# The three-part bf16 split of the first expert weights moves from GpSimd in the attention block to ScalarE and VectorE in the gates block

A Trainium2 kernel in raw Bass, reviewed for correctness before it was run.

## The reference

~~~python
import numpy as np
import jax
import jax.numpy as jnp
def _softmax(x, axis=-1):
    return jax.nn.softmax(x, axis=axis)
def _gelu(x):
    return jax.nn.gelu(x, approximate=True)
def _silu(x):
    return jax.nn.silu(x)
def _sigmoid(x):
    return jax.nn.sigmoid(x)
def _layernorm(x, axis=-1, eps=1e-05):
    m = jnp.mean(x, axis=axis, keepdims=True)
    v = jnp.var(x, axis=axis, keepdims=True)
    return (x - m) / jnp.sqrt(v + eps)
def _scatter_add(tgt, idx, src, axis=0):
    return tgt.at[idx].add(src)
def _segment_sum(src, seg, n):
    return jax.ops.segment_sum(src, seg, n)
kernel_name = 'mk_metaformer_d2_conv_nhwc256_r4_540b03'
def setup_inputs(seed: int=0):
    np.random.seed(seed)
    _w = jnp.asarray
    def _rec_inputs():
        import jax
        import jax.numpy as jnp
        _gk = jax.random.key(seed)
        x = -0.000125 + 0.9999 * jax.random.normal(jax.random.fold_in(_gk, 1), (8, 32, 32, 64), jnp.float32)
        return x
    x = _rec_inputs()
    def _L0_conv_setup():
        import jax, jax.numpy as jnp
        import numpy as np
        B, H, W, C = (8, 32, 32, 64)
        key = jax.random.key(seed)
        k1, k2 = jax.random.split(key)
        x = jax.random.normal(k1, (B, H, W, C), dtype=jnp.float32)
        gamma = jax.random.normal(k2, (), dtype=jnp.float32)
        return {'x': x, 'gamma': gamma}
    _L0_conv_all = _L0_conv_setup()
    _L0_conv_in = {k: v for k, v in _L0_conv_all.items() if k in ('gamma',)}
    del _L0_conv_all
    def _L0_ffn_setup():
        import jax, jax.numpy as jnp
        import numpy as np
        D_MODEL = 64
        N_EXPERTS = 16
        HIDDEN = 128
        SCALE = 0.02
        key = jax.random.key(seed)
        ks = jax.random.split(key, 5)
        x = jax.random.normal(ks[0], (4, 2048, D_MODEL), dtype=jnp.float32)
        gate_w = jax.random.normal(ks[1], (D_MODEL, N_EXPERTS), dtype=jnp.float32) * SCALE
        gate_b = jnp.zeros((N_EXPERTS,), dtype=jnp.float32)
        w1 = jax.random.normal(ks[2], (N_EXPERTS, D_MODEL, HIDDEN), dtype=jnp.float32) * SCALE
        w2 = jax.random.normal(ks[3], (N_EXPERTS, D_MODEL, HIDDEN), dtype=jnp.float32) * SCALE
        w3 = jax.random.normal(ks[4], (N_EXPERTS, HIDDEN, D_MODEL), dtype=jnp.float32) * SCALE
        return {'x': x, 'gate_w': gate_w, 'gate_b': gate_b, 'w1': w1, 'w2': w2, 'w3': w3}
    _L0_ffn_all = _L0_ffn_setup()
    _L0_ffn_in = {k: v for k, v in _L0_ffn_all.items() if k in ('gate_w', 'gate_b', 'w1', 'w2', 'w3')}
    del _L0_ffn_all
    def _L1_conv_setup():
        import jax, jax.numpy as jnp
        import numpy as np
        H_CONST = 1.0
        def binarize(w, H=H_CONST):
            return jnp.where(w >= 0, H, -H).astype(w.dtype)
        key = jax.random.key(seed)
        k1, k2 = jax.random.split(key)
        x = jax.random.normal(k1, (32, 56, 56, 64), dtype=jnp.float32)
        kernel = jax.random.normal(k2, (3, 3, 64, 64), dtype=jnp.float32) * 0.05
        return {'x': x, 'kernel': kernel}
    _L1_conv_all = _L1_conv_setup()
    _L1_conv_in = {k: v for k, v in _L1_conv_all.items() if k in ('kernel',)}
    del _L1_conv_all
    def _L1_ffn_setup():
        import jax, jax.numpy as jnp
        import numpy as np
        B, N, D = (16, 1024, 64)
        NUM_EXPERTS, TOP_K, HEADS = (4, 2, 4)
        N_EDGES = 262144
        LN_EPS = 1e-05
        def _layernorm(x, g, b):
            mu = x.mean(-1, keepdims=True)
            var = ((x - mu) ** 2).mean(-1, keepdims=True)
            return (x - mu) * jax.lax.rsqrt(var + LN_EPS) * g + b
        def _forward(x, edge_index, W_gat, att_src, att_dst, b_gat, ln_gamma, ln_beta, W1, b1, W2, b2):
            Bc, Nc, Dc = x.shape
            M = Bc * Nc
            x_flat = x.reshape(M, Dc)
            h = (x_flat @ W_gat).reshape(M, HEADS, NUM_EXPERTS)
            loops = jnp.arange(M, dtype=edge_index.dtype)
            src = jnp.concatenate([edge_index[0], loops])
            dst = jnp.concatenate([edge_index[1], loops])
            a_src = (h * att_src).sum(-1)
            a_dst = (h * att_dst).sum(-1)
            e = jax.nn.leaky_relu(a_src[src] + a_dst[dst], negative_slope=0.2)
            e_max = jax.ops.segment_max(e, dst, num_segments=M)
            ee = jnp.exp(e - e_max[dst])
            denom = jax.ops.segment_sum(ee, dst, num_segments=M)
            alpha = ee / (denom[dst] + 1e-16)
            msg = h[src] * alpha[:, :, None]
            agg = jax.ops.segment_sum(msg, dst, num_segments=M).reshape(M, HEADS * NUM_EXPERTS) + b_gat
            scores = _layernorm(agg, ln_gamma, ln_beta).reshape(M, HEADS, NUM_EXPERTS).mean(1)
            scores = scores.reshape(Bc, Nc, NUM_EXPERTS)
            topk_s, topk_i = jax.lax.top_k(scores, TOP_K)
            w = jax.nn.softmax(topk_s, axis=-1)
            out = jnp.zeros_like(x)
            for ei in range(NUM_EXPERTS):
                g = jnp.where(topk_i == ei, w, 0.0).sum(-1)
                hh = jax.nn.gelu(x @ W1[ei] + b1[ei], approximate=False)
                out = out + g[..., None] * (hh @ W2[ei] + b2[ei])
            return out
        key = jax.random.key(seed)
        ks = jax.random.split(key, 8)
        s = 0.05
        return {'x': jax.random.normal(ks[0], (B, N, D), jnp.float32), 'W_gat': jax.random.normal(ks[1], (D, HEADS * NUM_EXPERTS), jnp.float32) * s, 'att_src': jax.random.normal(ks[2], (HEADS, NUM_EXPERTS), jnp.float32) * s, 'att_dst': jax.random.normal(ks[3], (HEADS, NUM_EXPERTS), jnp.float32) * s, 'b_gat': jnp.zeros((HEADS * NUM_EXPERTS,), jnp.float32), 'ln_gamma': jnp.ones((HEADS * NUM_EXPERTS,), jnp.float32), 'ln_beta': jnp.zeros((HEADS * NUM_EXPERTS,), jnp.float32), 'W1': jax.random.normal(ks[4], (NUM_EXPERTS, D, 2 * D), jnp.float32) * s, 'b1': jnp.zeros((NUM_EXPERTS, 2 * D), jnp.float32), 'W2': jax.random.normal(ks[5], (NUM_EXPERTS, 2 * D, D), jnp.float32) * s, 'b2': jnp.zeros((NUM_EXPERTS, D), jnp.float32), 'edge_index': jax.random.randint(ks[6], (2, N_EDGES), 0, B * N, jnp.int32)}
    _L1_ffn_all = _L1_ffn_setup()
    _L1_ffn_in = {k: v for k, v in _L1_ffn_all.items() if k in ('W_gat', 'att_src', 'att_dst', 'b_gat', 'ln_gamma', 'ln_beta', 'W1', 'b1', 'W2', 'b2', 'edge_index')}
    del _L1_ffn_all
    return {'x': x, 'L0_conv_gamma': _L0_conv_in['gamma'], 'L0_ffn_gate_w': _L0_ffn_in['gate_w'], 'L0_ffn_gate_b': _L0_ffn_in['gate_b'], 'L0_ffn_w1': _L0_ffn_in['w1'], 'L0_ffn_w2': _L0_ffn_in['w2'], 'L0_ffn_w3': _L0_ffn_in['w3'], 'L1_conv_kernel': _L1_conv_in['kernel'], 'L1_ffn_W_gat': _L1_ffn_in['W_gat'], 'L1_ffn_att_src': _L1_ffn_in['att_src'], 'L1_ffn_att_dst': _L1_ffn_in['att_dst'], 'L1_ffn_b_gat': _L1_ffn_in['b_gat'], 'L1_ffn_ln_gamma': _L1_ffn_in['ln_gamma'], 'L1_ffn_ln_beta': _L1_ffn_in['ln_beta'], 'L1_ffn_W1': _L1_ffn_in['W1'], 'L1_ffn_b1': _L1_ffn_in['b1'], 'L1_ffn_W2': _L1_ffn_in['W2'], 'L1_ffn_b2': _L1_ffn_in['b2'], 'L1_ffn_edge_index': _L1_ffn_in['edge_index']}
def reference(x, L0_conv_gamma, L0_ffn_gate_w, L0_ffn_gate_b, L0_ffn_w1, L0_ffn_w2, L0_ffn_w3, L1_conv_kernel, L1_ffn_W_gat, L1_ffn_att_src, L1_ffn_att_dst, L1_ffn_b_gat, L1_ffn_ln_gamma, L1_ffn_ln_beta, L1_ffn_W1, L1_ffn_b1, L1_ffn_W2, L1_ffn_b2, L1_ffn_edge_index):
    import jax
    import jax.numpy as jnp
    def _L0_conv_ref(x, gamma):
        import jax, jax.numpy as jnp
        import numpy as np
        B, H, W, C = (8, 32, 32, 64)
        xp = jnp.transpose(x, (0, 3, 2, 1))
        b, c, w, h = xp.shape
        p = xp.reshape(b, c, w * h)
        q = jnp.swapaxes(p, 1, 2)
        s = jnp.einsum('bcn,bnd->bcd', p, q)
        m = jax.nn.softmax(s, axis=-1)
        n = jnp.einsum('bnc,bcd->bnd', q, m)
        n_new = jnp.swapaxes(n, 1, 2).reshape(b, c, w, h)
        out = gamma * n_new + xp
        return jnp.transpose(out, (0, 3, 2, 1))
    def _L0_ffn_ref(x, gate_w, gate_b, w1, w2, w3):
        import jax, jax.numpy as jnp
        import numpy as np
        D_MODEL = 64
        N_EXPERTS = 16
        HIDDEN = 128
        SCALE = 0.02
        n_experts = w1.shape[0]
        logits = jnp.einsum('bsd,de->bse', x, gate_w) + gate_b
        probs = jax.nn.softmax(logits, axis=-1)
        top_probs, top_idx = jax.lax.top_k(probs, 2)
        top_probs = top_probs / jnp.sum(top_probs, axis=-1, keepdims=True)
        dispatch = jnp.sum(jax.nn.one_hot(top_idx, n_experts, dtype=x.dtype) * top_probs[..., None], axis=-2)
        h1 = jnp.einsum('bsd,edh->bseh', x, w1)
        h2 = jnp.einsum('bsd,edh->bseh', x, w2)
        hidden = jax.nn.silu(h1) * h2
        expert_out = jnp.einsum('bseh,eho->bseo', hidden, w3)
        return jnp.einsum('bseo,bse->bso', expert_out, dispatch)
    def _L1_conv_ref(x, kernel):
        import jax, jax.numpy as jnp
        import numpy as np
        H_CONST = 1.0
        def binarize(w, H=H_CONST):
            return jnp.where(w >= 0, H, -H).astype(w.dtype)
        Wb = binarize(kernel)
        out = jax.lax.conv_general_dilated(x, Wb, window_strides=(1, 1), padding='SAME', dimension_numbers=('NHWC', 'HWIO', 'NHWC'))
        return out
    def _L1_ffn_ref(x, W_gat, att_src, att_dst, b_gat, ln_gamma, ln_beta, W1, b1, W2, b2, edge_index):
        import jax, jax.numpy as jnp
        import numpy as np
        B, N, D = (16, 1024, 64)
        NUM_EXPERTS, TOP_K, HEADS = (4, 2, 4)
        N_EDGES = 262144
        LN_EPS = 1e-05
        def _layernorm(x, g, b):
            mu = x.mean(-1, keepdims=True)
            var = ((x - mu) ** 2).mean(-1, keepdims=True)
            return (x - mu) * jax.lax.rsqrt(var + LN_EPS) * g + b
        def _forward(x, edge_index, W_gat, att_src, att_dst, b_gat, ln_gamma, ln_beta, W1, b1, W2, b2):
            Bc, Nc, Dc = x.shape
            M = Bc * Nc
            x_flat = x.reshape(M, Dc)
            h = (x_flat @ W_gat).reshape(M, HEADS, NUM_EXPERTS)
            loops = jnp.arange(M, dtype=edge_index.dtype)
            src = jnp.concatenate([edge_index[0], loops])
            dst = jnp.concatenate([edge_index[1], loops])
            a_src = (h * att_src).sum(-1)
            a_dst = (h * att_dst).sum(-1)
            e = jax.nn.leaky_relu(a_src[src] + a_dst[dst], negative_slope=0.2)
            e_max = jax.ops.segment_max(e, dst, num_segments=M)
            ee = jnp.exp(e - e_max[dst])
            denom = jax.ops.segment_sum(ee, dst, num_segments=M)
            alpha = ee / (denom[dst] + 1e-16)
            msg = h[src] * alpha[:, :, None]
            agg = jax.ops.segment_sum(msg, dst, num_segments=M).reshape(M, HEADS * NUM_EXPERTS) + b_gat
            scores = _layernorm(agg, ln_gamma, ln_beta).reshape(M, HEADS, NUM_EXPERTS).mean(1)
            scores = scores.reshape(Bc, Nc, NUM_EXPERTS)
            topk_s, topk_i = jax.lax.top_k(scores, TOP_K)
            w = jax.nn.softmax(topk_s, axis=-1)
            out = jnp.zeros_like(x)
            for ei in range(NUM_EXPERTS):
                g = jnp.where(topk_i == ei, w, 0.0).sum(-1)
                hh = jax.nn.gelu(x @ W1[ei] + b1[ei], approximate=False)
                out = out + g[..., None] * (hh @ W2[ei] + b2[ei])
            return out
        return _forward(x, edge_index, W_gat, att_src, att_dst, b_gat, ln_gamma, ln_beta, W1, b1, W2, b2)
    def _gn(v, G=32, eps=1e-05):
        B_, H_, W_, C_ = v.shape
        g = v.reshape(B_, H_, W_, G, C_ // G)
        m = jnp.mean(g, axis=(1, 2, 4), keepdims=True)
        s = jnp.var(g, axis=(1, 2, 4), keepdims=True)
        return ((g - m) / jnp.sqrt(s + eps)).reshape(v.shape)
    def _ln_c(v, eps=1e-06):
        m = jnp.mean(v, axis=-1, keepdims=True)
        s = jnp.var(v, axis=-1, keepdims=True)
        return (v - m) / jnp.sqrt(s + eps)
    def _ln_t(v, eps=1e-05):
        m = jnp.mean(v, axis=-1, keepdims=True)
        s = jnp.var(v, axis=-1, keepdims=True)
        return (v - m) / jnp.sqrt(s + eps)
    def _to_tokens(v):
        B_, H_, W_, C_ = v.shape
        return v.reshape(B_, H_ * W_, C_)
    def _from_tokens(t, like):
        return t.reshape(like.shape)
    x = x + _L0_conv_ref(_ln_c(x), L0_conv_gamma)
    t = _to_tokens(x)
    t = t + _L0_ffn_ref(_ln_t(t), L0_ffn_gate_w, L0_ffn_gate_b, L0_ffn_w1, L0_ffn_w2, L0_ffn_w3)
    x = _from_tokens(t, x)
    x = x + _L1_conv_ref(_ln_c(x), L1_conv_kernel)
    t = _to_tokens(x)
    t = t + _L1_ffn_ref(_ln_t(t), L1_ffn_W_gat, L1_ffn_att_src, L1_ffn_att_dst, L1_ffn_b_gat, L1_ffn_ln_gamma, L1_ffn_ln_beta, L1_ffn_W1, L1_ffn_b1, L1_ffn_W2, L1_ffn_b2, L1_ffn_edge_index)
    x = _from_tokens(t, x)
    return x
_drawn_inputs = setup_inputs
def setup_inputs(seed=0):
    import zlib
    import numpy as np
    out = dict(_drawn_inputs(seed))
    spreads = {'L0_ffn_gate_b': (0.0, 0.8),
     'L1_ffn_b_gat': (0.0, 0.8),
     'L1_ffn_ln_gamma': (1.0, 0.6),
     'L1_ffn_ln_beta': (0.0, 0.8),
     'L1_ffn_b1': (0.0, 0.8),
     'L1_ffn_b2': (0.0, 2.0)}
    factors = {'L0_ffn_gate_w': 8.0,
     'L0_ffn_w1': 8.0,
     'L0_ffn_w2': 8.0,
     'L0_ffn_w3': 8.0,
     'L1_ffn_W_gat': 8.0,
     'L1_ffn_att_src': 8.0,
     'L1_ffn_att_dst': 8.0,
     'L1_ffn_W1': 8.0,
     'L1_ffn_W2': 8.0}
    for name, (base, spread) in spreads.items():
        noise = np.random.default_rng([zlib.crc32(name.encode()), seed]).standard_normal(out[name].shape)
        drawn = base * np.exp(spread * noise) if base else spread * noise
        out[name] = jnp.asarray(drawn.astype(out[name].dtype))
    for name, factor in factors.items():
        out[name] = (out[name] * factor).astype(out[name].dtype)
    return out
~~~

## The kernel before

This version passed the check below.

Parts that the change does not touch are left out, as marked.

~~~python
from contextlib import ExitStack
import concourse.bass as bass
from concourse import mybir
F32 = mybir.dt.float32
BF16 = mybir.dt.bfloat16
I32 = mybir.dt.int32
U32 = mybir.dt.uint32
ALU = mybir.AluOpType
ACT = mybir.ActivationFunctionType
X = mybir.AxisListType.X
P = 128
B, HW_, C = 8, 1024, 64
N = B * HW_
T = N // P
E = 262144
EC = E // P
SRC_BITS = 13
KEY_ONE = 1 << 28
FIELDS = 1 << 15
BLK = 64
ROW = 24
HEADS, NE = 4, 4
Q = HEADS * (NE + 1)
FAR = -3.0e38
NONE = -1.0e30
class Steps:
    def __init__(self, engine, sem):
        self.engine, self.sem, self.n = engine, sem, 0
# ... lines 29 to 35 left out
class Arena:
    def __init__(self, nc, ctx, phase):
        self.nc, self.ctx, self.phase = nc, ctx, phase
    def sb(self, name, shape, dt=F32):
        return self.ctx.enter_context(self.nc.sbuf_tensor(f"{self.phase}_{name}", shape, dt))
    def ps(self, name, shape):
        return self.ctx.enter_context(self.nc.psum_tensor(f"{self.phase}_{name}", shape, F32))
    def sem(self, name):
        return self.nc.alloc_semaphore(f"{self.phase}_{name}")
# ... lines 45 to 49 left out
def constants(nc, edge_index, ident, p_sign, keys, zeros, x, x_sb, x_in):
    with ExitStack() as ctx:
# ... lines 52 to 60 left out
        block = ctx.enter_context(nc.Block())
        @block.gpsimd
        def _(pool):
            st = Steps(pool, made)
            st.link(pool.memset(ident[:, :], 0.0))
            st.link(pool.affine_select(out=ident[:, :], in_=ident[:, :], compare_op=ALU.not_equal, fill=1.0,
# ... lines 67 to 70 left out
        def _(dve):
            dve.wait_ge(made, 3)
            st = Steps(dve, signs)
            st.link(dve.tensor_scalar(part[:, :], part[:, :], 1, None, ALU.bitwise_and))
            st.link(dve.tensor_copy(bit[:, :], part[:, :]))
            st.mark(dve.tensor_scalar(p_sign[:, 0:1], bit[:, :], -2.0, 1.0, ALU.mult, ALU.add))
            st.link(dve.tensor_scalar(p_sign[:, 1:2], bit[:, :], 2.0, -1.0, ALU.mult, ALU.add))
            st = Steps(dve, steps)
            dve.wait_ge(loaded, 32)
            st.mark(dve.tensor_scalar(src_i[:, :], src_i[:, :], float(N - 1), None, ALU.min))
# ... lines 81 to 98 left out
class Sort:
    ROUND = 4 * P
    ROUNDS = EC // ROUND
    STAGES = range(12, 19)
# ... lines 103 to 110 left out
    def start(self, dve):
        self.st = Steps(dve, self.steps)
    def halves(self, buf, j):
        v = self.keys[buf][:, :].rearrange("p (b h d) -> p b h d", h=2, d=1 << j)
# ... lines 115 to 125 left out
    def exchange_first(self, dve, half, j, to, last=False):
# ... lines 127 to 139 left out
        if half == 1:
            self.cur = to
    def early(self, dve, count=1):
        for _ in range(count):
            if self.stage < self.STAGES[0]:
# ... lines 145 to 186 left out
    def copy_round(self, act, bank, stage, back, r):
        act.wait_ge(self.turned, (stage * 2 + back) * self.ROUNDS + r + 1)
        act.activation(self.keys[1][:, r * self.ROUND:(r + 1) * self.ROUND], bank, ACT.Copy).then_inc(self.copied, 1)
def gather(pool, to, rows, index, done, bound=None):
    where = bass.IndirectOffsetOnAxis(ap=index, axis=0)
# ... lines 192 to 195 left out
class Search:
    L = 64
    def __init__(self, nc, a, name, base, before, keys_dram, pivots_dram, ends_dram, ends_f, starts_f,
                 less, found=None):
        L = self.L
# ... lines 201 to 230 left out
    def count(self, dve, n):
        L, less, counts, at = self.L, self.less, self.counts, self.at
        if n == 0:
            self.st = Steps(dve, self.steps)
        st = self.st
        if n == 0:
# ... lines 237 to 329 left out
def two_weights(dve, st, a, name, out, tops, masks, gap, gap_exp, gap_ready, exp_ready, nth=0):
    G, K = out.shape[1], out.shape[2]
    w = [a.sb(name + f"_w{n}", [P, G]) for n in range(2)]
    dve.tensor_tensor(gap[:, :], tops[1][:, :], tops[0][:, :], ALU.subtract).then_inc(gap_ready, 1)
    dve.wait_ge(exp_ready, nth + 1)
    st.link(dve.tensor_scalar(w[1][:, :], gap_exp[:, :], 1.0, None, ALU.add))
# ... lines 336 to 339 left out
    st.link(dve.tensor_tensor(out, masks[0][:, :, :], masks[1][:, :, :], ALU.add))
TB = T // B
EARLY_TILES = 20
def split_rows(dve, st, y, rough, parts, ready):
    for n in (1, 0):
        st.link(dve.tensor_copy(rough[:, :, :], y[:, :, :]))
        st.mark(dve.tensor_copy(parts[:, :, n, :], rough[:, :, :]))
        st.link(dve.tensor_tensor(y[:, :, :], y[:, :, :], rough[:, :, :], ALU.subtract))
    dve.tensor_copy(parts[:, :, 2, :], y[:, :, :]).then_inc(ready, 1)
def split_weights(dve, st, w, remainder, same, cross):
    st.link(dve.tensor_copy(same[0], w))
    st.link(dve.tensor_copy(cross[C:2 * C], w[C:2 * C]))
    st.link(dve.tensor_tensor(remainder, w, same[0], ALU.subtract))
    st.link(dve.tensor_copy(same[1], remainder))
    st.link(dve.tensor_tensor(cross[0:C], remainder[0:C], same[1][0:C], ALU.subtract))
class SplitWeights:
    def __init__(self, a, w1, w2):
        self.sources = (w1, w2)
        self.K, self.H = w1.shape[0], w1.shape[2]
        width = self.K * self.H
        self.w = [a.sb(f"w{n}", [P, width]) for n in range(2)]
        self.left = a.sb("left", [P, width])
        self.ws = [[a.sb(f"w{m}_part{n}", [P, width], BF16) for n in range(3)] for m in range(2)]
        self.loaded = a.sem("weights_in")
        self.parted = a.sem("weights_split")
    def load(self, act):
        for n, source in enumerate(self.sources):
            for half in range(2):
                act.dma_start(self.w[n][half * C:(half + 1) * C, :].rearrange("c (e h) -> c e h", e=self.K),
                              source.rearrange("e c h -> c e h")).then_inc(self.loaded, 16)
    def split(self, pool):
        pool.wait_ge(self.loaded, 64)
        st = Steps(pool, self.parted)
        for w, parts in zip(self.w, self.ws):
            split_weights(pool, st, w[:, :], self.left[:, :], [parts[0][:, :], parts[1][:, :]], parts[2][:, :])
def attention(nc, gamma, x_sb, x_in, stacks, ident, sort, weights):
    with ExitStack() as ctx:
        a = Arena(nc, ctx, "attention")
        y = a.sb("y", [P, TB, C])
        y1 = a.sb("y1", [P, TB, C])
        parts = a.sb("parts", [P, TB, 3, C])
        rough = a.sb("rough", [P, TB, C], BF16)
        aT = a.sb("aT", [C, TB * P])
        gam = a.sb("gam", [P, 1])
        top = a.sb("top", [C, 1])
        probs = a.sb("probs", [C, C])
        total = a.sb("total", [C, 1])
        part = a.sb("part", [C, 1])
        gram = a.ps("gram", [C, 512])
        mix = a.ps("mix", [P, TB * C])
        turned = a.ps("turned", [C, TB * P])
        turned1 = [a.ps(f"turned1_{n}", [P, TB * P]) for n in range(2)]
        n0 = Norm(a, "n0", TB, C, 1e-6)
        n1 = Norm(a, "n1", TB, C, 1e-5)
        gam_in = a.sem("gam_in")
        steps = a.sem("dve_steps")
        y_ready = a.sem("y_ready")
        y_turned = a.sem("y_turned")
        aT_ready = a.sem("aT_ready")
        gram_ready = a.sem("gram_ready")
        shift_ready = a.sem("shift_ready")
        exp_ready = a.sem("exp_ready")
        probs_ready = a.sem("probs_ready")
        mix_ready = a.sem("mix_ready")
        normed = a.sem("normed")
        y1_ready = a.sem("y1_ready")
        y1_turned = a.sem("y1_turned")
        y1_copied = a.sem("y1_copied")
        block = ctx.enter_context(nc.Block())
        @block.sync
        def _(sp):
            sp.dma_start(gam[:, :], gamma.to_broadcast([P, 1])).then_inc(gam_in, 16)
            weights.load(sp)
        @block.gpsimd
        def _(pool):
            weights.split(pool)
        @block.vector
        def _(dve):
            dve.wait_ge(gam_in, 16)
            dve.wait_ge(x_in, 16)
            sort.start(dve)
            for b in range(B):
                st = LoopSteps(dve, steps, b, 21)
                xb = x_sb[:, b * TB:(b + 1) * TB, :]
                n0.vector(dve, st, y[:, :, :], xb, b, y_ready, lambda: sort.early(dve))
                st.link(dve.tensor_tensor(xb, xb, y[:, :, :], ALU.add))
                sort.early(dve)
                dve.wait_ge(gram_ready, b + 1)
                dve.tensor_reduce(top[:, :], gram[:, 0:C], X, ALU.max, negate=True).then_inc(shift_ready, 1)
                sort.early(dve)
                dve.wait_ge(exp_ready, b + 1)
                st.link(dve.reciprocal(part[:, :], total[:, :]))
                dve.tensor_scalar(probs[:, :], probs[:, :], part[:, 0:1], None, ALU.mult).then_inc(probs_ready, 1)
                sort.early(dve)
                dve.wait_ge(mix_ready, b + 1)
                st.link(dve.scalar_tensor_tensor(xb, mix[:, :].rearrange("p (t c) -> p t c", t=TB), gam[:, 0:1],
                                                 xb, ALU.mult, ALU.add))
                n1.vector(dve, st, y1[:, :, :], xb, b, normed, lambda: sort.early(dve))
                split_rows(dve, st, y1, rough, parts, y1_ready)
                sort.early(dve, 2)
                dve.wait_ge(y1_turned, 2 * b + 2)
                st.end()
        @block.scalar
        def _(act):
            with act.Fori(0, B) as b:
                n0.scalar(act, b)
                act.wait_ge(y_turned, b + 1)
                act.activation(aT[:, :], turned[:, :], ACT.Copy).then_inc(aT_ready, 1)
                act.wait_ge(shift_ready, b + 1)
                act.activation(probs[:, :], gram[:, 0:C], ACT.Exp, bias=top[:, 0:1], accum_out=total[:, :])\
                    .then_inc(exp_ready, 1)
                n1.scalar(act, b)
                for n in range(2):
                    act.wait_ge(y1_turned, 2 * b + n + 1)
                    act.activation(stacks[n][:, bass.ds(b * TB * P, TB * P)], turned1[n][:, :], ACT.Copy)\
                        .then_inc(y1_copied, 1)
        @block.tensor
        def _(pe):
            spare = pe.alloc_register(f"pe_spare_{a.phase}"), gam_in, 16
            with pe.Fori(0, B) as b:
                pe.wait_ge(y_ready, b + 1)
                for t in range(TB):
                    ins = pe.matmul(gram[:, 0:C], y[:, t, :], y[:, t, :], start=(t == 0), stop=(t == TB - 1))
                ins.then_inc(gram_ready, 1)
                for t in range(TB):
                    ins = pe.transpose(turned[:, t * P:(t + 1) * P], y[:, t, :], ident[:, :])
                ins.then_inc(y_turned, 1)
                pe.wait_ge(aT_ready, b + 1)
                pe.wait_ge(probs_ready, b + 1)
                for t in range(TB):
                    ins = pe.matmul(mix[:, t * C:(t + 1) * C], aT[:, t * P:(t + 1) * P], probs[:, :],
                                    start=True, stop=True)
                ins.then_inc(mix_ready, 1)
                wait_apart(pe, y1_ready, b + 1, spare)
                for n in range(2):
                    for t in range(TB):
                        stack = parts[:, t, n:n + 2, :].rearrange("p n c -> p (n c)")
                        ins = pe.transpose(turned1[n][:, t * P:(t + 1) * P], stack, ident[:, :])
                    ins.then_inc(y1_turned, 1)
def gates(nc, gate_w, gate_b, stacks, weightsT, ident, sort):
    K = gate_w.shape[1]
    with ExitStack() as ctx:
        a = Arena(nc, ctx, "gates")
        gw = a.sb("gw", [P, K])
        left = a.sb("left", [P, K])
        gws = [a.sb(f"gw_part{n}", [P, K], BF16) for n in range(3)]
        gb = a.sb("gb", [P, K])
        logits = a.sb("logits", [P, T, K])
        gap, gap_exp = a.sb("gap", [P, T]), a.sb("gap_exp", [P, T])
        dispatch = a.sb("dispatch", [P, T, K])
        rough = a.sb("rough", [P, T, K], BF16)
        parts = a.sb("parts", [P, T, 3, K])
        logit_ps = a.ps("logit_ps", [P, 2, 512])
        turned = a.ps("turned", [3 * K, 4, 512])
        loaded = a.sem("gate_in")
        split = a.sem("gate_split")
        logits_ready = a.sem("logits_ready")
        steps = a.sem("gate_steps")
        gap_ready = a.sem("gap_ready")
        gap_exp_ready = a.sem("gap_exp_ready")
        parts_ready = a.sem("parts_ready")
        bank_turned = a.sem("bank_turned")
        bank_copied = a.sem("bank_copied")
        block = ctx.enter_context(nc.Block())
        @block.sync
        def _(sp):
            sp.dma_start(gw[0:C, :], gate_w).then_inc(loaded, 16)
            sp.dma_start(gw[C:P, :], gate_w).then_inc(loaded, 16)
            sp.dma_start(gb[:, :], gate_b.partition_broadcast(P)).then_inc(loaded, 16)
        @block.tensor
        def _(pe):
            pe.wait_ge(split, 5)
            for t in range(T):
                for n in range(3):
                    ins = pe.matmul(logit_ps[:, t // 32, (t % 32) * K:(t % 32 + 1) * K],
                                    stacks[n // 2][:, t * P:(t + 1) * P], gws[n][:, :], start=(n == 0), stop=(n == 2))
            ins.then_inc(logits_ready, 1)
            pe.wait_ge(parts_ready, 1)
            for q in range(T // 4):
                if q >= 4:
                    pe.wait_ge(bank_copied, q - 3)
                for t in range(4 * q, 4 * q + 4):
                    ins = pe.transpose(turned[:, q % 4, (t % 4) * P:(t % 4 + 1) * P],
                                       parts[:, t, :, :].rearrange("p n k -> p (n k)"), ident[:, :])
                ins.then_inc(bank_turned, 1)
        @block.vector
        def _(dve):
            dve.wait_ge(loaded, 48)
            st = Steps(dve, split)
            split_weights(dve, st, gw[:, :], left[:, :], [gws[0][:, :], gws[1][:, :]], gws[2][:, :])
            st = Steps(dve, steps)
            sort.early(dve, 4)
            dve.wait_ge(logits_ready, 1)
            bias = gb[:, :].unsqueeze(1).to_broadcast([P, 32, K])
            for n in range(2):
                st.mark(dve.tensor_tensor(logits[:, 32 * n:32 * n + 32, :],
                                          logit_ps[:, n, :].rearrange("p (t k) -> p t k", k=K), bias, ALU.add))
            dve.wait_ge(steps, st.n)
            masks, tops = top_two(dve, st, a, "gate", logits[:, :, :], T, K)
            two_weights(dve, st, a, "gate", dispatch[:, :, :], tops, masks, gap, gap_exp, gap_ready, gap_exp_ready)
            for n in range(2):
                st.link(dve.tensor_copy(rough[:, :, :], dispatch[:, :, :]))
                st.mark(dve.tensor_copy(parts[:, :, n, :], rough[:, :, :]))
                st.link(dve.tensor_tensor(dispatch[:, :, :], dispatch[:, :, :], rough[:, :, :], ALU.subtract))
            dve.tensor_copy(parts[:, :, 2, :], dispatch[:, :, :]).then_inc(parts_ready, 1)
            sort.early(dve, 6)
        @block.scalar
        def _(act):
            act.wait_ge(gap_ready, 1)
            act.activation(gap_exp[:, :], gap[:, :], ACT.Exp).then_inc(gap_exp_ready, 1)
            for q in range(T // 4):
                act.wait_ge(bank_turned, q + 1)
                act.activation(weightsT[:, q * 512:(q + 1) * 512], turned[:, q % 4, :], ACT.Copy).then_inc(bank_copied, 1)
def experts(nc, weights, w3, x_sb, stacks, weightsT, ident, sort, keys, pivots, zeros, cleared):
    K, H, ws = weights.K, weights.H, weights.ws
    G = 4 * P
    GROUPS = N // G
    LAG = 2
    TURN_AT = (5, 14)
    ACROSS, BELOW = (7, 6), (16, 21)
    assert GROUPS == 2 + 2 * len(sort.STAGES)
    with ExitStack() as ctx:
        a = Arena(nc, ctx, "experts")
        u3 = a.sb("u3", [H, K, C])
        pick = a.sb("pick", [3 * K, K])
        select = a.sb("select", [3 * K, K, H], BF16)
        add_halves = a.sb("add_halves", [P, C])
        gated = a.sb("gated", [H, 2, G])
        product = a.sb("product", [H, 2, G])
        hidden = a.sb("hidden", [H, 4, G])
        sums = a.sb("sums", [P, G])
        h1 = a.ps("h1", [H, 2, G])
        h2 = a.ps("h2", [H, 2, G])
# ... lines 573 to 577 left out
        clearing = a.sem("clearing")
        made = a.sem("weights_split")
        h1_ready = a.sem("h1_ready")
        h2_ready = a.sem("h2_ready")
# ... lines 582 to 590 left out
        def _(pe):
# ... lines 592 to 611 left out
            def group(g, first, turns=0, stage=None):
                tokens = [s[:, bass.ds(g * G, G)] for s in stacks]
                for e in range(K):
                    n = g * K + e
                    wait_apart(pe, h1_read, n + 1, spare)
                    for part in range(3):
                        ins = pe.matmul(h1[:, e % 2, :], ws[0][part][:, e * H:(e + 1) * H], tokens[part // 2],
                                        start=(part == 0), stop=(part == 2))
                    ins.then_inc(h1_ready, 1)
                    rounds(stage, e, 0)
                    wait_apart(pe, hidden_ready, n + 1, spare)
                    pe.matmul(spread_w[:, e % 2, :], select[:, e, :], weightsT[:, bass.ds(g * G, G)],
                              start=True, stop=True)
                    if e == LAG:
                        wait_apart(pe, acc_read, g + 1, spare)
                    for part in range(3):
                        ins = pe.matmul(h2[:, e % 2, :], ws[1][part][:, e * H:(e + 1) * H], tokens[part // 2],
                                        start=(part == 0), stop=(part == 2))
                    ins.then_inc(h2_ready, 1)
# ... lines 631 to 644 left out
        def _(act):
            act.wait_ge(made, 5)
            def copy_sums(g):
                act.wait_ge(back_ready, g + 1)
                act.wait_ge(hidden_read, g * K + K + 4)
                act.activation(sums[:, :], acc[:, :], ACT.Copy).then_inc(acc_read, 1)
            def group(g, first, stage=None):
                for e in range(K):
# ... lines 653 to 669 left out
        def _(dve):
            for sem, free in ((h1_read, 2), (h2_read, 2), (hidden_ready, 2), (hidden_read, 4), (acc_read, 1),
                              (back_ready, 1), (added, 1), (sort.copied, 1)):
                dve.sem_inc(sem, free)
            st = Steps(dve, made)
            st.mark(dve.tensor_copy(add_halves[0:C, :], ident[0:C, 0:C]))
            st.mark(dve.tensor_copy(add_halves[C:P, :], ident[C:P, C:P]))
# ... lines 677 to 751 left out
class LastWeights:
    def __init__(self, a, W_gat, W1):
        self.W_gat, self.W1 = W_gat, W1
        self.K, self.H = W1.shape[0], W1.shape[2]
        F = HEADS * NE
# ... lines 757 to 759 left out
        self.us = [a.sb(f"u1_part{n}", [P, self.K * self.H], BF16) for n in range(3)]
        self.left = a.sb("left", [P, self.K * self.H])
        self.loaded = a.sem("last_weights_in")
        self.parted = a.sem("last_weights_split")
    def load(self, sp):
        for half in range(2):
            sp.dma_start(self.wg[half * C:(half + 1) * C, :], self.W_gat).then_inc(self.loaded, 16)
            sp.dma_start(self.u1[half * C:(half + 1) * C, :].rearrange("c (e h) -> c e h", e=self.K),
                         self.W1.rearrange("e c h -> c e h")).then_inc(self.loaded, 16)
    def split(self, dve):
        dve.wait_ge(self.loaded, 64)
        st = Steps(dve, self.parted)
        for w, parts in ((self.wg, self.wgs), (self.u1, self.us)):
            split_weights(dve, st, w[:, :], self.left[:, 0:w.shape[1]], [parts[0][:, :], parts[1][:, :]], parts[2][:, :])
def convolve(nc, kernel_w, x_sb, stacks, ident, keys, pivots, ends_dram, kept, blocks_i, ends_f, starts_f,
             find_last, last_weights, room):
    S = 32
    PAD = S + 2
    with ExitStack() as ctx:
# ... lines 779 to 787 left out
        y = a.sb("y", [P, TB, C])
        parts = a.sb("parts", [P, TB, 3, C])
        y4 = a.sb("y4", [P, TB, C])
        parts4 = a.sb("parts4", [P, TB, 3, C])
# ... lines 792 to 812 left out
        block = ctx.enter_context(nc.Block())
        @block.gpsimd
        def _(pool):
            find.number(pool)
# ... lines 817 to 834 left out
        def _(dve):
# ... lines 836 to 839 left out
            dve.wait_ge(loaded, 32)
            st = Steps(dve, signed)
            st.link(dve.tensor_scalar(cw[:, :], cw[:, :], 0.0, None, ALU.is_ge))
            st.mark(dve.tensor_scalar(signs[:, 0, :], cw[:, :], 2.0, -1.0, ALU.mult, ALU.add))
# ... lines 844 to 847 left out
            def before(b):
                st = LoopSteps(dve, steps2, b, 12)
                n2.vector(dve, st, y[:, :, :], x_sb[:, bass.ds(b * TB, TB), :], b, normed2)
                split_rows(dve, st, y, rough, parts, y_ready)
                st.end()
            def behind(b):
# ... lines 854 to 875 left out
            find_last.count(dve, 1)
            last_weights.split(dve)
            find.count(dve, 2)
            dve.wait_ge(kept_in, 16)
            st = Steps(dve, kept_steps)
            st.link(dve.tensor_scalar(kept_up[:, :], kept[:, :], 1.0, float(P * BLK - 1), ALU.max, ALU.add))
            st.link(dve.tensor_copy(kept_i[:, :], kept_up[:, :]))
            st.link(dve.tensor_scalar(blocks_i[:, :], kept_i[:, :], 13, None, ALU.logical_shift_right))
        @block.scalar
        def _(act):
            act.wait_ge(signed, 5)
            def pad(b, first):
                if not first:
                    act.wait_ge(conv_ready, b)
                for n in range(2):
# ... lines 891 to 894 left out
                    for w in range(3):
                        left, right = max(1 - w, 0), min(S, S + 1 - w)
                        act.activation(padded[:, n, w, 1:S + 1, left:right], image[:, :, left + w - 1:right + w - 1],
                                       ACT.Copy).then_inc(padded_ready, 1)
            def stack(b):
                for n in range(2):
# ... lines 901 to 942 left out
def publish(nc, last_weights, find_last, att_src, att_dst, b1, W2, b2, stacks, eo, ident, rows, ad_sb, table, a_dst_dram,
            keys_dram, ends_f, starts_f, edge_ad_dram, blocks_i, chunk_f, first_dst):
    K, H, wgs, us = last_weights.K, last_weights.H, last_weights.wgs, last_weights.us
    F = HEADS * NE
    G = 4 * P
    GROUPS = N // G
    LAG = 2
    with ExitStack() as ctx:
# ... lines 951 to 1088 left out
        def _(act):
            act.wait_ge(loaded, 80)
            def copy_sums(g):
                act.wait_ge(back_ready, g + 1)
                act.wait_ge(hidden_read, g * K + K + 4)
                act.activation(sums[:, :, :], acc[:, :, :], ACT.Copy).then_inc(acc_read, 1)
            def group(g, first):
                for e in range(K):
# ... lines 1097 to 1138 left out
def edge_loop(nc, keys_dram, table, edge_ad_dram, edge_rows_dram, blocks_i, chunk_f, last_dst, state):
    W = BLK // 2
    W1 = W + 1
    with ExitStack() as ctx:
# ... lines 1143 to 1188 left out
        LAST = E // W - 1
# ... lines 1190 to 1239 left out
        def _(dve):
# ... lines 1241 to 1265 left out
            with dve.Fori(0, blocks) as i:
                st = LoopSteps(dve, steps, i, 42)
                for s in range(2):
# ... lines 1269 to 1280 left out
                    st.link(dve.tensor_tensor_scan(flat(tops), flat(fresh[s]), flat(score), 0.0, ALU.add, ALU.max))
                    st.mark(dve.tensor_tensor(gaps[:, 1, :, :], score[:, :, 1:W1], tops[:, :, 1:W1], ALU.subtract))
                    st.link(dve.tensor_tensor(before[:, :, :], tops[:, :, 0:W], fresh[s][:, :, 1:W1], ALU.add))
                    dve.tensor_tensor(gaps[:, 0, :, :], before[:, :, :], tops[:, :, 1:W1], ALU.subtract)\
                        .then_inc(gaps_ready, 1)
                    dve.wait_ge(stored[s], i * 16 + 16 * s)
# ... lines 1287 to 1305 left out
        def _(act):
            blocks = act.value_load(blocks_i[0:1, 0:1], min_val=1, max_val=EC // BLK)
            with act.Fori(0, blocks) as i:
                for s in range(2):
# ... lines 1310 to 1314 left out
                    act.wait_ge(summed[s], i + 1)
                    act.activation(out[s][:, :, 0:Q], sums[:, :, 1:W1].rearrange("p q w -> p w q"), ACT.Copy)
                    act.activation(out[s][:, :, Q:ROW], tops[:, :, 1:W1].rearrange("p h w -> p w h"), ACT.Copy)\
                        .then_inc(copied[s], 1)
def join_chunks(nc, ends_dram, edge_rows_dram, ident, chunk_f, blocks_i, first_dst, last_dst, state):
    W1 = P + 1
    with ExitStack() as ctx:
# ... lines 1322 to 1362 left out
        def _(dve):
            st = Steps(dve, steps)
            per_head = cols[:, 1, :].rearrange("p (h k) -> p h k", h=HEADS)
            st.mark(dve.tensor_copy(cols[:, 0, :], state[:, 0:Q]))
# ... lines 1367 to 1379 left out
            st.link(dve.scalar_tensor_tensor(beyond[:, :], first_dst[:, :], float(N), beyond[:, :], ALU.is_ge, ALU.add))
            st.link(dve.tensor_scalar(end_f[:, :], end_f[:, :], 1.0, None, ALU.subtract))
            st.link(dve.scalar_tensor_tensor(end_f[:, :], beyond[:, :], float(2 * E), end_f[:, :], ALU.mult, ALU.add))
            st.link(dve.tensor_copy(last_i[:, :], end_f[:, :]))
# ... lines 1384 to 1389 left out
            st.link(dve.tensor_tensor(joined[:, 1:P], row[:, 3, 1:P], row[:, 2, 0:P - 1], ALU.is_equal))
            st.link(dve.tensor_scalar(pens[:, :], same[:, :], 1.0, -FAR, ALU.subtract, ALU.mult))
            st.link(dve.tensor_tensor_scan(tops[:, :], pens[:, :], row[:, 1, :], 0.0, ALU.add, ALU.max))
            st.mark(dve.tensor_tensor(gaps[:, 1, :], row[:, 1, :], tops[:, :], ALU.subtract))
            st.mark(dve.memset(gaps[:, 0, 0:1], FAR))
            st.link(dve.tensor_tensor(gaps[:, 0, 1:P], tops[:, 0:P - 1], pens[:, 1:P], ALU.add))
            dve.tensor_tensor(gaps[:, 0, 1:P], gaps[:, 0, 1:P], tops[:, 1:P], ALU.subtract).then_inc(gaps_ready, 1)
            dve.wait_ge(exps_ready, 1)
            st.link(dve.tensor_tensor(terms[:, :], row[:, 0, :], exps[:, 1, :], ALU.mult))
# ... lines 1399 to 1401 left out
            st.link(dve.tensor_tensor(carry[:, 1, 1:P], tops[:, 0:P - 1], joined[:, 1:P], ALU.mult))
            st.link(dve.tensor_scalar(none[:, :], joined[:, :], 1.0, -NONE, ALU.subtract, ALU.mult))
            st.link(dve.tensor_tensor(carry[:, 1, :], carry[:, 1, :], none[:, :], ALU.add))
            marks["carry"] = st.n
# ... lines 1406 to 1409 left out
            st.link(dve.tensor_tensor(new[:, Q:ROW], old[:, Q:ROW], carried, ALU.max))
            st.mark(dve.tensor_tensor(gap2[:, 0, :], old[:, Q:ROW], new[:, Q:ROW], ALU.subtract))
            dve.tensor_tensor(gap2[:, 1, :], carried, new[:, Q:ROW], ALU.subtract).then_inc(gap2_ready, 1)
            dve.wait_ge(steps, st.n)
            dve.wait_ge(exp2_ready, 1)
# ... lines 1415 to 1431 left out
        def _(act):
# ... lines 1433 to 1436 left out
            act.activation(exp2[:, :, :], gap2[:, :, :], ACT.Exp).then_inc(exp2_ready, 1)
        @block.gpsimd
        def _(pool):
            pool.wait_ge(steps, marks["node"])
# ... lines 1441 to 1447 left out
def route(nc, b_gat, ln_gamma, ln_beta, edge_rows_dram, table, ends_f, starts_f, last_ends, last_starts, rows,
          ad_sb, x_sb, eo, out_dram):
    F = HEADS * NE
    PARTS = 4
    TP = T // PARTS
    with ExitStack() as ctx:
# ... lines 1454 to 1492 left out
        def _(dve):
            st = Steps(dve, steps)
            st.mark(dve.memset(edge[:, :, 0:Q], 0.0))
            st.mark(dve.memset(edge[:, :, Q:ROW], NONE))
            st.mark(dve.tensor_tensor(empty[:, :], starts_f[:, :], ends_f[:, :], ALU.is_equal))
            st.link(dve.tensor_scalar(at_f[:, :], ends_f[:, :], 1.0, None, ALU.subtract))
            st.link(dve.scalar_tensor_tensor(at_f[:, :], empty[:, :], float(2 * E), at_f[:, :], ALU.mult, ALU.add))
            st.link(dve.tensor_scalar(at_f[:, :], at_f[:, :], 0.0, None, ALU.max))
# ... lines 1501 to 1503 left out
            dve.wait_ge(vec_in, 48)
            st.link(dve.tensor_tensor(times[:, :], last_ends[:, :], last_starts[:, :], ALU.subtract))
            st.link(dve.tensor_scalar(absent[:, :], times[:, :], 0.0, NONE, ALU.is_le, ALU.mult))
            for n in range(PARTS):
# ... lines 1508 to 1516 left out
                st.link(dve.tensor_tensor(top[:, :, :], top[:, :, :], edge[:, now, Q:ROW], ALU.max))
                st.mark(dve.tensor_tensor(gap[:, 2, :, :], shared[:, :, :], top[:, :, :], ALU.subtract))
                st.mark(dve.tensor_tensor(gap[:, 0, :, :], edge[:, now, Q:ROW], top[:, :, :], ALU.subtract))
                gaps_marks.append(st.n)
                dve.tensor_tensor(gap[:, 1, :, :], mine[:, :, :], top[:, :, :], ALU.subtract).then_inc(gaps_ready, 1)
                dve.wait_ge(exps_ready, n + 1)
                def by_head(v):
# ... lines 1524 to 1557 left out
        def _(act):
            for n in range(PARTS):
# ... lines 1560 to 1564 left out
                act.activation(gap2_exp[:, :], gap2[:, :], ACT.Exp).then_inc(gap2_exp_ready, 1)
        @block.gpsimd
        def _(pool):
            pool.wait_ge(steps, marks["at"])
# ... lines 1569 to 1580 left out
def build(nc, x, gamma, gate_w, gate_b, w1, w2, w3, kernel_w, W_gat, att_src, att_dst, b_gat, ln_gamma, ln_beta,
          W1, b1, W2, b2, edge_index, out):
    keys_dram = nc.dram_tensor("keys_dram", (E,), F32).ap()
    pivots_dram = nc.dram_tensor("pivots_dram", (E // BLK,), F32).ap()
    ends_dram = nc.dram_tensor("ends_dram", (N + 1,), F32).ap()
    last_src_dram = nc.dram_tensor("last_src_dram", (N + 1,), F32).ap()
    table = nc.dram_tensor("table", (N, ROW), F32).ap()
    a_dst_dram = nc.dram_tensor("a_dst_dram", (N, HEADS), F32).ap()
    edge_ad_dram = nc.dram_tensor("edge_ad_dram", (E, HEADS), F32).ap()
    edge_rows_dram = nc.dram_tensor("edge_rows_dram", (E, ROW), F32).ap()
    with ExitStack() as ctx:
# ... lines 1592 to 1594 left out
        x_sb = a.sb("x_sb", [P, T, C])
        blocks_i = a.sb("blocks_i", [P, 1], I32)
        chunk_f = a.sb("chunk_f", [P, 1])
        first_dst = a.sb("first_dst", [P, 1])
        last_dst = a.sb("last_dst", [P, 1])
        state = a.sb("state", [P, ROW])
        ends_f = a.sb("ends_f", [P, T])
        starts_f = a.sb("starts_f", [P, T])
        kept = a.sb("kept", [P, 1])
        last_ends, last_starts = a.sb("last_ends", [P, T]), a.sb("last_starts", [P, T])
        ad_sb = a.sb("ad_sb", [P, T, HEADS])
        rows = a.sb("rows", [P, T, ROW])
        stacks = [a.sb(f"stack{n}", [P, N], BF16) for n in range(2)]
        x_in = a.sem("x_in")
        with ExitStack() as sorting:
            b = Arena(nc, sorting, "sorting")
            keys = [b.sb(f"keys{n}", [P, EC]) for n in range(3)]
            zeros = b.sb("zeros", [P, EC])
            sort = Sort(b, keys, p_sign)
            weights = SplitWeights(b, w1, w2)
            constants(nc, edge_index, ident, p_sign, keys, zeros, x, x_sb, x_in)
            with ExitStack() as inner:
                weightsT = Arena(nc, inner, "inner").sb("weightsT", [3 * w1.shape[0], N], BF16)
                attention(nc, gamma, x_sb, x_in, stacks, ident, sort, weights)
                gates(nc, gate_w, gate_b, stacks, weightsT, ident, sort)
                experts(nc, weights, w3, x_sb, stacks, weightsT, ident, sort, keys_dram, pivots_dram, zeros,
                        [v.rearrange("n k -> (n k)") for v in (edge_ad_dram, edge_rows_dram)])
        eo = a.sb("eo", [P, T, NE * C])
        with ExitStack() as inner:
            b = Arena(nc, inner, "graph")
            find_last = Search(nc, b, "last_src", N, kept[0:1, :], keys_dram, pivots_dram, last_src_dram, last_ends,
                               last_starts, b.sb("less", [P, T, Search.L], BF16))
            last_weights = LastWeights(b, W_gat, W1)
            convolve(nc, kernel_w, x_sb, stacks, ident, keys_dram, pivots_dram, ends_dram, kept, blocks_i, ends_f, starts_f,
                     find_last, last_weights, eo[:, :, 0:Search.L])
            publish(nc, last_weights, find_last, att_src, att_dst, b1, W2, b2, stacks, eo, ident, rows, ad_sb, table,
                    a_dst_dram, keys_dram, ends_f, starts_f, edge_ad_dram, blocks_i, chunk_f, first_dst)
        edge_loop(nc, keys_dram, table, edge_ad_dram, edge_rows_dram, blocks_i, chunk_f, last_dst, state)
        join_chunks(nc, ends_dram, edge_rows_dram, ident, chunk_f, blocks_i, first_dst, last_dst, state)
        route(nc, b_gat, ln_gamma, ln_beta, edge_rows_dram, table, ends_f, starts_f, last_ends, last_starts, rows, ad_sb,
              x_sb, eo, out)
_INS = ["x", "L0_conv_gamma", "L0_ffn_gate_w", "L0_ffn_gate_b", "L0_ffn_w1", "L0_ffn_w2", "L0_ffn_w3",
        "L1_conv_kernel", "L1_ffn_W_gat", "L1_ffn_att_src", "L1_ffn_att_dst", "L1_ffn_b_gat", "L1_ffn_ln_gamma",
        "L1_ffn_ln_beta", "L1_ffn_W1", "L1_ffn_b1", "L1_ffn_W2", "L1_ffn_b2", "L1_ffn_edge_index"]
_OUTS = [((B, 32, 32, C), "float32")]
def kernel(**inputs):
    import numpy as _np
    import concourse.bacc as _bacc
    from concourse import mybir as _mybir
# ... lines 1644 to 1646 left out
    for name in _INS:
        a = _np.ascontiguousarray(inputs[name])
        arrays[f"in_{name}_dram"] = a
        args.append(nc.dram_tensor(f"in_{name}_dram", a.shape, _mybir.dt.from_np(a.dtype), kind="ExternalInput").ap())
    for i, (shape, dtype) in enumerate(_OUTS):
        dt = _mybir.dt.from_np(_np.dtype(dtype))
        args.append(nc.dram_tensor(f"out_{i}_dram", shape, dt, kind="ExternalOutput").ap())
# ... lines 1654 to 1658 left out
~~~

## The change

The split of `w1` and `w2` into three bf16 parts leaves GpSimd and the attention block. In the gates block ScalarE now makes the rounded copies and VectorE makes the two subtractions, handing over through the semaphores `cast` and `subtracted`. The four early sort steps that VectorE ran there are dealt out as two plus two, so that they fill the time while ScalarE rounds. The weight loads stay in the attention block, and the experts block should find the same parts as before.

~~~diff
--- before.py
+++ after.py
@@ -360,19 +360,32 @@
         self.w = [a.sb(f"w{n}", [P, width]) for n in range(2)]
         self.left = a.sb("left", [P, width])
         self.ws = [[a.sb(f"w{m}_part{n}", [P, width], BF16) for n in range(3)] for m in range(2)]
         self.loaded = a.sem("weights_in")
-        self.parted = a.sem("weights_split")
+        self.cast = a.sem("weights_cast")
+        self.subtracted = a.sem("weights_subtracted")
     def load(self, act):
         for n, source in enumerate(self.sources):
             for half in range(2):
                 act.dma_start(self.w[n][half * C:(half + 1) * C, :].rearrange("c (e h) -> c e h", e=self.K),
                               source.rearrange("e c h -> c e h")).then_inc(self.loaded, 16)
-    def split(self, pool):
-        pool.wait_ge(self.loaded, 64)
-        st = Steps(pool, self.parted)
-        for w, parts in zip(self.w, self.ws):
-            split_weights(pool, st, w[:, :], self.left[:, :], [parts[0][:, :], parts[1][:, :]], parts[2][:, :])
+    def cast_rough(self, act, m):
+        w, (same0, same1, cross) = self.w[m], self.ws[m]
+        if m == 0:
+            act.wait_ge(self.loaded, 64)
+        act.activation(same0[:, :], w[:, :], ACT.Copy)
+        act.activation(cross[C:2 * C, :], w[C:2 * C, :], ACT.Copy).then_inc(self.cast, 1)
+    def subtract_rough(self, dve, m):
+        dve.wait_ge(self.cast, 2 * m + 1)
+        dve.tensor_tensor(self.left[:, :], self.w[m][:, :], self.ws[m][0][:, :], ALU.subtract)\
+            .then_inc(self.subtracted, 1)
+    def cast_middle(self, act, m):
+        act.wait_ge(self.subtracted, 2 * m + 1)
+        act.activation(self.ws[m][1][:, :], self.left[:, :], ACT.Copy).then_inc(self.cast, 1)
+    def subtract_middle(self, dve, m):
+        dve.wait_ge(self.cast, 2 * m + 2)
+        dve.tensor_tensor(self.ws[m][2][0:C, :], self.left[0:C, :], self.ws[m][1][0:C, :], ALU.subtract)\
+            .then_inc(self.subtracted, 1)
 def attention(nc, gamma, x_sb, x_in, stacks, ident, sort, weights):
     with ExitStack() as ctx:
         a = Arena(nc, ctx, "attention")
         y = a.sb("y", [P, TB, C])
@@ -409,11 +422,8 @@
         @block.sync
         def _(sp):
             sp.dma_start(gam[:, :], gamma.to_broadcast([P, 1])).then_inc(gam_in, 16)
             weights.load(sp)
-        @block.gpsimd
-        def _(pool):
-            weights.split(pool)
         @block.vector
         def _(dve):
             dve.wait_ge(gam_in, 16)
             dve.wait_ge(x_in, 16)
@@ -475,9 +485,9 @@
                     for t in range(TB):
                         stack = parts[:, t, n:n + 2, :].rearrange("p n c -> p (n c)")
                         ins = pe.transpose(turned1[n][:, t * P:(t + 1) * P], stack, ident[:, :])
                     ins.then_inc(y1_turned, 1)
-def gates(nc, gate_w, gate_b, stacks, weightsT, ident, sort):
+def gates(nc, gate_w, gate_b, stacks, weightsT, ident, sort, weights):
     K = gate_w.shape[1]
     with ExitStack() as ctx:
         a = Arena(nc, ctx, "gates")
         gw = a.sb("gw", [P, K])
@@ -527,9 +537,12 @@
             dve.wait_ge(loaded, 48)
             st = Steps(dve, split)
             split_weights(dve, st, gw[:, :], left[:, :], [gws[0][:, :], gws[1][:, :]], gws[2][:, :])
             st = Steps(dve, steps)
-            sort.early(dve, 4)
+            for m in range(2):
+                weights.subtract_rough(dve, m)
+                sort.early(dve, 2)
+                weights.subtract_middle(dve, m)
             dve.wait_ge(logits_ready, 1)
             bias = gb[:, :].unsqueeze(1).to_broadcast([P, 32, K])
             for n in range(2):
                 st.mark(dve.tensor_tensor(logits[:, 32 * n:32 * n + 32, :],
@@ -544,8 +557,11 @@
             dve.tensor_copy(parts[:, :, 2, :], dispatch[:, :, :]).then_inc(parts_ready, 1)
             sort.early(dve, 6)
         @block.scalar
         def _(act):
+            for m in range(2):
+                weights.cast_rough(act, m)
+                weights.cast_middle(act, m)
             act.wait_ge(gap_ready, 1)
             act.activation(gap_exp[:, :], gap[:, :], ACT.Exp).then_inc(gap_exp_ready, 1)
             for q in range(T // 4):
                 act.wait_ge(bank_turned, q + 1)
@@ -1615,9 +1631,9 @@
             constants(nc, edge_index, ident, p_sign, keys, zeros, x, x_sb, x_in)
             with ExitStack() as inner:
                 weightsT = Arena(nc, inner, "inner").sb("weightsT", [3 * w1.shape[0], N], BF16)
                 attention(nc, gamma, x_sb, x_in, stacks, ident, sort, weights)
-                gates(nc, gate_w, gate_b, stacks, weightsT, ident, sort)
+                gates(nc, gate_w, gate_b, stacks, weightsT, ident, sort, weights)
                 experts(nc, weights, w3, x_sb, stacks, weightsT, ident, sort, keys_dram, pivots_dram, zeros,
                         [v.rearrange("n k -> (n k)") for v in (edge_ad_dram, edge_rows_dram)])
         eo = a.sb("eo", [P, T, NE * C])
         with ExitStack() as inner:
~~~

## The check

The check is the build for the chip, then a run in the instruction-level simulator with its race detector on. The run must end, and the outputs must be finite and agree with the reference within bounds. The ways it can end:

A. it passes
B. a data race: two accesses to the same memory (SBUF, PSUM or DRAM) that nothing orders, a PSUM bank conflict among them
C. a semaphore race: a wait that different increments can meet, or an increment or clear that is not ordered with a wait and can change what the wait sees
D. deadlock or hang: instructions wait on each other for ever, whether the build finds the cycle, the simulator stops, or the run times out
E. NaN or inf turns up in an output or on the way
F. wrong values: finite, but they differ from the reference by more than the check allows
G. a read of memory that was never written or still holds another tile's data, or an access out of bounds
H. the build refuses the kernel: no space, an operand or instruction that the hardware rules do not allow, or a check of the builder such as low-precision accumulation
I. the chip stops the program with an error

## The review, before the run

**Handshake counts.** ScalarE runs `cast_rough(0)`, `cast_middle(0)`, `cast_rough(1)`, `cast_middle(1)` and raises `cast` to 1, 2, 3, 4. VectorE runs `subtract_rough(0)`, `subtract_middle(0)`, `subtract_rough(1)`, `subtract_middle(1)` and raises `subtracted` to 1, 2, 3, 4.
- The VectorE waits are `2 * m + 1` and `2 * m + 2`, so 1, 2, 3, 4 on `cast`. The ScalarE waits are 1 and 3 on `subtracted`.
- Each semaphore has a single incrementing engine, is never cleared and is used once, so no wait can be met by a foreign increment.

**Deadlock.** `cast` 1 needs only `loaded` 64: four DMAs of 16 that `weights.load(sp)` still issues in attention. `subtracted` 1 needs `cast` 1, `cast` 2 needs `subtracted` 1, and `cast` 3 needs nothing further. ScalarE reaches `gap_ready` only after its weight work, and VectorE finishes its share before it makes `gap`. PE waits on `split`, on `parts_ready`, which needs ScalarE's `gap_exp`, and on `bank_copied`, none of which depends on a later PE step. No cycle is found.

**DMA across a block end.** The weight loads may outlive the attention block. `x_in` is waited for in the same way, in the block after its load. The `w` tensors and the new semaphores belong to the outer `sorting` arena, so attention's exit does not free them. VectorE reads `w[m]` without waiting on `loaded`, but `cast` orders it through ScalarE's wait.

**`same0` without its own increment.** In `cast_rough` only the second activation increments `cast`. The version that passed does the same in `edge_loop`: `out[s][:, :, 0:Q]` is written with no increment and the next activation signals `copied[s]`. ScalarE's in-order completion is therefore already relied on.

**`left`, shared by both matrices.**
- `cast_middle(0)` reads it on ScalarE. `subtract_rough(1)` overwrites it after VectorE has waited for `cast` 2 and 3, so that pair is ordered.
- `subtract_middle(0)` reads what `subtract_rough(0)` wrote on the same engine. The chain `subtracted` 1, `cast_middle(0)`, `cast` 2 puts a real completion between them, which matters because the Trainium skill's Vector engine page says the pipeline drain does not make a same-engine read-after-write safe.
- `subtract_middle(0)` reads `left[0:C]`, and `subtract_rough(1)` then overwrites it on VectorE. The wait between them is `cast` 3, which ScalarE can raise without seeing `subtracted` 2. Only VectorE's in-order issue separates this write-after-read. An in-order streaming engine consumes the earlier inputs before the later results land, so the values are safe. A detector that demanded a completion wait even here would report it. This place deserves the least trust.

**`ws` parts.** `cross[C:2C]` is written by ScalarE and `cross[0:C]` by VectorE, on disjoint partitions. The experts block's PE reads them after the gates block ends. `weightsT`, written last by ScalarE in gates and read by PE in experts, relies on the same block end.

**Operands.** The activations go from fp32 to bf16 on partitions 0–127 or 64–127. Both inputs of `subtract_middle` start at partition 0. Mixed fp32 and bf16 subtraction on VectorE already occurs in `split_weights(dve, ...)` for `gw`. The width is 16 × 128 = 2048 elements. Nothing accumulates in bf16.

**Numerics.** ScalarE `Copy` computes in fp32 and already moves the sort keys. The remainder is taken from the stored `same0`, so any rounding by ScalarE is carried into the later parts. `cross[C:2C]` comes from the same rounding as `same0`.

**Sort and space.** `early(2)` twice equals the old `early(4)`, and `sort` keeps its own steps semaphore. No tensor is added. One semaphore is removed and two are added, a net one more. `parted` of this class has no visible user left, and `made` in experts is a separate semaphore. Attention without a GpSimd section matches gates, which had none.

Chances: A 0.78, B 0.14, C 0.01, D 0.02, E 0.005, F 0.015, G 0.01, H 0.015, I 0.005.

Forecast: A

## The result

The version failed with a data race.

~~~text
RaceCondition: Single-core race (core 0)
WRITE(sorting_left) without proper synchronization with prior op READ(sorting_left) which is DVE instruction #382, but this WRITE is only synchronized with DVE instructions through #379.
Prior Instruction I-1164 : DVE TensorTensor wait:S[sorting_weights_cast]>=2 out=[dt.bfloat16@sorting_w0_part2_set:[[2048, 64], [1, 2048]]] in=[dt.float32@sorting_left_set:[[2048, 64], [1, 2048]], dt.bfloat16@sorting_w0_part1_set:[[2048, 64], [1, 2048]]] op=AluOpType.subtract  update:S[sorting_weights_subtracted]++1
Current Instruction I-1166 : DVE TensorTensor wait:S[sorting_weights_cast]>=3 out=[dt.float32@sorting_left_set:[[2048, 128], [1, 2048]]] in=[dt.float32@sorting_w1_set:[[2048, 128], [1, 2048]], dt.bfloat16@sorting_w1_part0_set:[[2048, 128], [1, 2048]]] op=AluOpType.subtract  update:S[sorting_weights_subtracted]++1
~~~

## The repair

A later version passed the same check. Against the failing version:

~~~diff
--- before.py
+++ after.py
@@ -370,18 +370,20 @@
                               source.rearrange("e c h -> c e h")).then_inc(self.loaded, 16)
     def cast_rough(self, act, m):
         w, (same0, same1, cross) = self.w[m], self.ws[m]
         if m == 0:
             act.wait_ge(self.loaded, 64)
         act.activation(same0[:, :], w[:, :], ACT.Copy)
         act.activation(cross[C:2 * C, :], w[C:2 * C, :], ACT.Copy).then_inc(self.cast, 1)
     def subtract_rough(self, dve, m):
         dve.wait_ge(self.cast, 2 * m + 1)
+        if m:
+            dve.wait_ge(self.subtracted, 2 * m)
         dve.tensor_tensor(self.left[:, :], self.w[m][:, :], self.ws[m][0][:, :], ALU.subtract)\
             .then_inc(self.subtracted, 1)
     def cast_middle(self, act, m):
         act.wait_ge(self.subtracted, 2 * m + 1)
         act.activation(self.ws[m][1][:, :], self.left[:, :], ACT.Copy).then_inc(self.cast, 1)
     def subtract_middle(self, dve, m):
         dve.wait_ge(self.cast, 2 * m + 2)
         dve.tensor_tensor(self.ws[m][2][0:C, :], self.left[0:C, :], self.ws[m][1][0:C, :], ALU.subtract)\
             .then_inc(self.subtracted, 1)
~~~

## Why

**The fault.** `left` is one scratch tensor shared by both weight matrices. `subtract_middle(0)` reads `self.left[0:C, :]`. The next thing VectorE does is `subtract_rough(1)`, which overwrites all of `self.left[:, :]`. In the gates loop over `m` nothing stands between those two calls, because `sort.early(dve, 2)` sits before `subtract_middle`.

The only wait between that read and the overwrite is `dve.wait_ge(self.cast, 2 * m + 1)`, which is `cast` 3 for `m` = 1. ScalarE's order shows what that value proves:

- `cast_rough(0)` raises `cast` to 1.
- `cast_middle(0)` waits for `subtracted` 1 and raises `cast` to 2.
- `cast_rough(1)` has no wait of its own, since the `loaded` wait is under `if m == 0:`. It raises `cast` to 3.

So `cast` 3 implies only `subtracted` 1, the end of `subtract_rough(0)`. `subtract_middle(0)` gives `subtracted` 2, and ScalarE has not asked for that. Once `cast` is 2, `subtract_middle(0)` and `cast_rough(1)` can run side by side.

**The message.** The prior instruction waits for `S[sorting_weights_cast]>=2` and writes `sorting_w0_part2_set`, so it is `subtract_middle(0)`. The current one waits for `>=3`, reads `sorting_w1_set` and writes `sorting_left_set`, so it is `subtract_rough(1)`. The read covers 64 partitions and the write 128, so they overlap on all 64 partitions read. The tool calls the read DVE instruction #382 and says the write is synchronized only through #379. Issue order on VectorE does not count as synchronization here.

**How the old code avoided it.** The removed `split` ran `split_weights`, which ends with `st.link(dve.tensor_tensor(cross[0:C], remainder[0:C], same[1][0:C], ALU.subtract))`. That read of `remainder` was linked before the second matrix rewrote it. The `link` and `mark` methods of `Steps` are left out. That a link raises the semaphore fits `pe.wait_ge(split, 5)` against five links, and that it also waits is inferred from its use beside `mark`.

**The repair.** `dve.wait_ge(self.subtracted, 2 * m)` under `if m:` waits for `subtracted` 2 when `m` is 1. VectorE alone raises `subtracted`, and its second increment comes from `subtract_middle(0)`. The overwrite therefore starts after the read has completed. This is a real ordering, not a way to quiet the checker. It cannot block for ever, because the awaited instruction precedes it on the same engine and needs only `cast` 2.

No wait is needed for `m` = 0, where no earlier use of `left` exists in this class. The two added lines are the whole repair, and the version with them passed. The rest of the handshake, including `same0` without its own increment, was therefore acceptable to the check.

**Not settled.** #379 is probably part of an early sort step between `subtract_rough(0)` and `subtract_middle(0)`, but the count runs through `sort.early`, whose body is mostly left out. No run shows whether the simulated values were wrong.

## On a chip

Probably only the checker objects for this pair: both instructions walk `left` in the same element order on one engine, and the Trainium skill's PSUM page calls VectorE's queue strict FIFO, so each old element should be read before its new value lands. That is an inference, since the Trainium skill's Vector engine page measures stale data for a same-engine read-after-write and gives no measurement for an overwrite behind a read, and nothing was run on a chip.

## The review in hindsight

The review found the exact pair and the exact reason, and called it the place that "deserves the least trust". It then chose A, with B at 0.14. The observation "Only VectorE's in-order issue separates this write-after-read" was right. The step that went wrong was to answer it with "so the values are safe". That argues about values, while the check includes a race detector, and the next sentence concedes that a detector "that demanded a completion wait even here would report it". It was left at that, on the unchecked assumption that this detector accepts issue order.

Visible code bore on the question. The deleted path put a link on the last read of `remainder` before the next matrix. `split_rows` reads `rough` under `st.mark` and places an `st.link` before the next trip overwrites it. The gates loop over `rough` and `dispatch` has the same shape, though in both the link also carries a read-after-write. `LastWeights.split` runs `split_weights` on VectorE with one shared `left`, links included. A kernel that orders its same-engine reuse this way, in a version that passed, suggests that the detector wants it.

The precedent cited from `edge_loop` concerns one increment covering an earlier instruction of the same engine. It held, but it says nothing about an overwrite that does not wait for the earlier read to complete.

## What to carry to other kernels

When a chain of linked steps on one engine is split into a handshake between two, list every dependency that the old links carried, including a scratch buffer overwritten behind a read on the same engine. For each wait, work out which increment of the other engine's input it really proves: here `cast` 3 proved `subtracted` 1, not 2. The race detector does not take issue order on VectorE as ordering, so before a scratch is overwritten, check that a wait or an explicit drain proves the completion of each earlier reader, including a reader on the same engine.
